# A change to a kernel

A Trainium2 kernel in Tile for eight cores. Each change is traced through the code before it is run; then its result is given, and at the end why.

## The inputs

From the reference program:

~~~python
kernel_name = 'mk_decoder_preln_d1_seqx_r4_6a5b68'
~~~

The reference program's inputs, by name, type and shape, before any split over the cores:

~~~text
x: bfloat16 [16, 256, 512]
ctx_2048: bfloat16 [16, 256, 512]
L0_attn_wq: bfloat16 [1024, 512]
L0_attn_wk: bfloat16 [256, 512]
L0_attn_wv: bfloat16 [128, 512]
L0_attn_wo: bfloat16 [512, 512]
L0_attn_lambda_q1: bfloat16 [16]
L0_attn_lambda_k1: bfloat16 [16]
L0_attn_lambda_q2: bfloat16 [16]
L0_attn_lambda_k2: bfloat16 [16]
L0_ffn_gate_w: bfloat16 [8, 512]
L0_ffn_w_gate: bfloat16 [8, 512, 352]
L0_ffn_w_up: bfloat16 [8, 512, 352]
L0_ffn_w_down: bfloat16 [8, 352, 512]
L0_ffn_sw_gate: bfloat16 [512, 1408]
L0_ffn_sw_up: bfloat16 [512, 1408]
L0_ffn_sw_down: bfloat16 [1408, 512]
L0_ffn_shared_gate_w: bfloat16 [512, 1]
~~~

## The kernel

This version passes the check below. Parts that the changes do not touch are left out, as marked.

~~~python
import math
import numpy as np
import concourse.bass as bass
import concourse.tile as tile
from concourse import mybir
from concourse.libnrt import ArmIdentity, get_dma_mask_from_physical
F16 = mybir.dt.float16
F32 = mybir.dt.float32
BF = mybir.dt.bfloat16
ACT = mybir.ActivationFunctionType
ALU = mybir.AluOpType
U32 = mybir.dt.uint32
I32 = mybir.dt.int32
AX = mybir.AxisListType
BOUND = 60.0 * 60.0
LAMBDA_INIT = 0.8 - 0.6 * math.exp(-0.3 * 12)
def input_shard_spec():
    all8 = ("core_a", "core_b", "hbm")
    return {"x": (all8, None, None), "ctx_2048": (all8, None, None)}
def _tables():
    inv = 1.0 / 10000.0 ** (np.arange(0, 16, 2, dtype=np.float32) / 16)
    fr = np.arange(256, dtype=np.float32)[:, None] * inv[None]
# ... lines 23 to 33 left out
    return np.concatenate(
        [np.eye(128), tab[0], tab[1], np.tile(km, (4, 1)), np.tile(qm, (4, 1))], -1
    ).astype(np.float32)
class _Tracer:
    def __init__(self):
        self.events = set()
    def run(self, *gens):
        live = [[g, 0.0, None] for g in gens]
        now = 0.0
        while live:
            ready = [v for v in live if v[2] is None or v[2] in self.events]
            assert ready, [v[2] for v in live]
            for v in ready:
                if v[2] is not None:
                    v[1], v[2] = max(v[1], now), None
            v = min(ready, key=lambda v: v[1])
            now = max(now, v[1])
            try:
                c = next(v[0])
            except StopIteration:
                live.remove(v)
                continue
            if isinstance(c, float):
                v[1] += c
            else:
                v[2] = c
    def note(self, *key):
        self.events.add(key)
_PA = {}
def _core(node, logical):
    if not _PA:
        for k in range(512):
            a = ArmIdentity(k, n=512)
            _PA[a.node_id_4, a.logical] = a.pa
    return _PA[node, logical]
def kernel(tc, ins, outs):
    nc = tc.nc
    x_d, ctx_d = ins["x"], ins["ctx_2048"]
    const = nc.inline_tensor(_tables(), name="consts")
    CAP = 128
    NEXP = 8
    x1d = nc.dram_tensor("x1d", [4, 128, 512], F32)
    with tc.tile_pool(name="w", bufs=1) as wp, tc.tile_pool(name="s", bufs=1) as sp, tc.tile_pool(
        name="e", bufs=3
    ) as ep, tc.tile_pool(name="t", bufs=2) as tp, tc.tile_pool(name="pt", bufs=3) as ptp, tc.tile_pool(name="q", bufs=4) as qp, tc.tile_pool(
        name="r3", bufs=3
    ) as rp3, tc.tile_pool(name="p2", bufs=5) as pp2, tc.tile_pool(
        name="pm", bufs=8, space=bass.MemoryType.PSUM
    ) as psM:
        x_sb = [sp.tile([128, 512], BF, name=f"x_sb{t}", tag=f"xy{t}") for t in range(4)]
        xv = x_d[:, :, :].rearrange("b (t p) f -> p (b t) f", p=128)
        for t in range(2):
            nc.sync.dma_start(out=x_sb[t][:], in_=xv[:, t, :])
        cst = ptp.tile([128, 384], F32, name="cst", tag="pt")
        rope_t = wp.tile([128, 128], F32, name="rope_t")
        nc.sync.dma_start(out=cst[:, 0:128], in_=const[:, 0:128])
        nc.sync.dma_start(out=rope_t[:], in_=const[:, 128:256])
        nc.sync.dma_start(out=cst[:, 128:384], in_=const[:, 256:512])
        wnat = sp.tile([128, 15, 512], BF, name="wnat", tag="big")
        nc.sync.dma_start(out=wnat[:, 8:10], in_=ins["L0_attn_wk"][:, :].rearrange("(t p) f -> p t f", p=128))
        nc.sync.dma_start(out=wnat[:, 10:11], in_=ins["L0_attn_wv"][:, :].rearrange("(t p) f -> p t f", p=128))
        nc.sync.dma_start(out=wnat[:, 0:4], in_=ins["L0_attn_wq"][0:512, :].rearrange("(t p) f -> p t f", p=128))
        nc.sync.dma_start(out=wnat[:, 4:8], in_=ins["L0_attn_wq"][512:1024, :].rearrange("(t p) f -> p t f", p=128))
        for t in range(2, 4):
            nc.sync.dma_start(out=x_sb[t][:], in_=xv[:, t, :])
        nc.sync.dma_start(out=wnat[:, 11:15], in_=ins["L0_attn_wo"][:, :].rearrange("(t p) f -> p t f", p=128))
        ctx_sb = wp.tile([128, 4, 512], BF, name="ctx_sb")
        nc.sync.dma_start(out=ctx_sb[:], in_=ctx_d[:, :, :].rearrange("b (t p) f -> p (b t) f", p=128))
        lam = wp.tile([128, 4, 16], BF, name="lam")
        for i, n in enumerate(["q1", "k1", "q2", "k2"]):
            nc.sync.dma_start(out=lam[:, i, :], in_=ins["L0_attn_lambda_" + n][:].partition_broadcast(128))
        gw = sp.tile([8, 512], BF, name="gw", tag="xn3_0")
        nc.sync.dma_start(out=gw[:], in_=ins["L0_ffn_gate_w"][:, :])
        gT = wp.tile([128, 4, 9], BF, name="gT")
        nc.sync.dma_start(out=gT[:, :, 8:9], in_=ins["L0_ffn_shared_gate_w"][:, :].rearrange("(k p) o -> p k o", p=128))
        s_g = wp.tile([128, 4, 1408], BF, name="s_g")
        s_u = wp.tile([128, 4, 1408], BF, name="s_u")
        s_d = wp.tile([128, 11, 512], BF, name="s_d")
        nc.sync.dma_start(out=s_g[:], in_=ins["L0_ffn_sw_gate"][:, :].rearrange("(k p) f -> p k f", p=128))
        nc.sync.dma_start(out=s_u[:], in_=ins["L0_ffn_sw_up"][:, :].rearrange("(k p) f -> p k f", p=128))
        nc.sync.dma_start(out=s_d[:], in_=ins["L0_ffn_sw_down"][:, :].rearrange("(k p) f -> p k f", p=128))
        def load_expert(e):
            wgu = ep.tile([128, 2, 4, 384], BF, name="wgu")
            wdn = ep.tile([128, 3, 512], BF, name="wdn")
            nc.gpsimd.memset(wgu[:, :, :, 352:384], 0.0)
            nc.sync.dma_start(out=wgu[:, 0, :, 0:352], in_=ins["L0_ffn_w_gate"][e, :, :].rearrange("(k p) f -> p k f", p=128))
            nc.sync.dma_start(out=wgu[:, 1, :, 0:352], in_=ins["L0_ffn_w_up"][e, :, :].rearrange("(k p) f -> p k f", p=128))
            nc.sync.dma_start(out=wdn[:, 0:2], in_=ins["L0_ffn_w_down"][e, 0:256, :].rearrange("(k p) f -> p k f", p=128))
            nc.sync.dma_start(out=wdn[0:96, 2], in_=ins["L0_ffn_w_down"][e, 256:352, :])
            return wgu, wdn
        idb = wp.tile([128, 128], BF, name="idb")
        idh = wp.tile([128, 128], F16, name="idh")
        km = wp.tile([128, 4, 128], BF, name="km")
        qm = wp.tile([128, 2, 128], BF, name="qm")
# ... lines 128 to 131 left out
        mhalf = wp.tile([128, 1], F32, name="mhalf")
        nc.vector.memset(mhalf[:], -0.5)
        onesf = wp.tile([128, 1], F32, name="onesf")
        nc.vector.memset(onesf[:], 1.0)
        onesb = wp.tile([128, 128], F16, name="onesb")
        nc.gpsimd.memset(onesb[:], 1.0)
        before = wp.tile([128, 128], F16, name="before")
# ... lines 139 to 141 left out
        iota8 = wp.tile([128, 8], F32, name="iota8")
        iotas = wp.tile([128, NEXP * CAP], F16, name="iotas")
        nc.gpsimd.iota(iotas[:], pattern=[[1, NEXP * CAP]], base=0, channel_multiplier=0, allow_small_or_imprecise_dtypes=True)
        base8 = wp.tile([128, 8], F32, name="base8")
        nc.gpsimd.iota(iota8[:], pattern=[[1, 8]], base=0, channel_multiplier=0, allow_small_or_imprecise_dtypes=True)
        nc.gpsimd.iota(base8[:], pattern=[[CAP, 8]], base=0, channel_multiplier=0, allow_small_or_imprecise_dtypes=True)
        hsel = wp.tile([128, 4], BF, name="hsel")
        nc.gpsimd.memset(hsel[:], 0.0)
        for j in range(4):
            nc.gpsimd.memset(hsel[32 * j : 32 * j + 32, j : j + 1], 1.0)
        flag = wp.tile([128, 8], F32, name="flag")
        nc.vector.memset(flag[:], 0.0)
        kmax = wp.tile([4, 4], F32, name="kmax")
        lp = wp.tile([128, 2, 16], F32, name="lp")
        l12 = wp.tile([128, 2], F32, name="l12")
        nlam = wp.tile([128, 1], F32, name="nlam")
        def lambdas():
            nc.vector.tensor_tensor(lp[:], lam[:, 0:4:2, :], lam[:, 1:4:2, :], op=ALU.mult)
            nc.vector.tensor_reduce(l12[:], lp[:], axis=AX.X, op=ALU.add)
            nc.scalar.activation(l12[:], l12[:], ACT.Exp)
            nc.vector.tensor_tensor(nlam[:], l12[:, 1:2], l12[:, 0:1], op=ALU.subtract)
            nc.vector.tensor_scalar(nlam[:], nlam[:], -LAMBDA_INIT, 1.0 - LAMBDA_INIT, op0=ALU.add, op1=ALU.mult)
        def layernorm(dst, src, scale=1.0):
            st = tp.tile([128, 6], F32, name="st")
            mv = tp.tile([128, 2], F32, name="mv")
            rs = tp.tile([128, 1], F32, name="rs")
            nc.vector.bn_stats(st[:], src)
            nc.vector.bn_aggr(mv[:], st[:])
            nc.gpsimd.tensor_scalar(rs[:], mv[:, 1:2], 1e-5, None, op0=ALU.add)
            nc.gpsimd.tensor_tensor(rs[:], rs[:], mhalf[:], op=ALU.pow)
            if scale != 1.0:
                nc.gpsimd.tensor_scalar(rs[:], rs[:], scale, None, op0=ALU.mult)
            nc.vector.tensor_scalar(dst, src, mv[:, 0:1], rs[:], op0=ALU.subtract, op1=ALU.mult)
        def transpose_tok(dstT, src, tt, eng=None):
            p = psM.tile([128, 4, 128], F16, name="pm")
            for k in range(4):
                nc.tensor.transpose(p[:, k, :], src[:, k * 128 : (k + 1) * 128], idh[:])
            (eng or nc.scalar.copy)(dstT[:, :, tt * 128 : (tt + 1) * 128], p[:])
        wT = wp.tile([128, 4, 1408], BF, name="wT")
        woT = wp.tile([128, 4, 512], BF, name="woT")
        def tr_w(dst, t0, n, col0):
            for k in range(4):
                p = psM.tile([128, 512], BF, name="pm")
                for j in range(n):
                    nc.tensor.transpose(p[:, j * 128 : (j + 1) * 128], wnat[:, t0 + j, k * 128 : (k + 1) * 128], idb[:])
                o = dst[:, k, col0 : col0 + n * 128]
                if k % 2:
                    nc.scalar.copy(o, p[:, : n * 128])
                else:
                    nc.vector.tensor_copy(o, p[:, : n * 128])
        x1 = [sp.tile([128, 512], F32, name=f"x1_{t}") for t in range(4)]
        class Attention:
            def __init__(self, b):
                self.b = b
                self.qT = {}
                self.ready = set()
            def cs(self, qt, i):
                return rope_t[:, qt * 64 + i * 16 : qt * 64 + i * 16 + 16]
            def rope(self, ps, nh, c, s):
                t1 = rp3.tile([128, nh, 16], F16, name="rt1", tag="rt")
                t2 = rp3.tile([128, nh, 2, 8], F16, name="rt2", tag="rt")
                pv = ps.rearrange("p (h d) -> p h d", d=16)
                pr = ps.rearrange("p (h a d) -> p h a d", a=2, d=8)
                nc.vector.tensor_tensor(t1[:], pv, c.unsqueeze(1).to_broadcast([128, nh, 16]), op=ALU.mult)
                for a in range(2):
                    nc.vector.tensor_tensor(
                        t2[:, :, a, :], pr[:, :, 1 - a, :],
                        s[:, a * 8 : a * 8 + 8].unsqueeze(1).to_broadcast([128, nh, 8]), op=ALU.mult,
                    )
                return t1, t2[:].rearrange("p h a d -> p h (a d)")
            def q_proj(self, i):
                qpad = self.qpad[i] = sp.tile([128, 2, 8, 4, 32], F16, name=f"qpad{i}")
                nc.gpsimd.memset(qpad[:], 0.0)
                for qt in range(2):
                    ps = psM.tile([128, 512], F32, name="pm")
# ... lines 217 to 225 left out
            def prologue(self):
                b = self.b
                self.xnT = rp3.tile([128, 4, 256], F16, name="xnT", tag="xT")
                self.qpad = {}
                kpad = sp.tile([128, 2, 4, 4, 32], F16, name="kpad")
                self.kT = tp.tile([128, 4, 256], F16, name="kT")
                self.vaug = tp.tile([128, 2, 8, 17], F16, name="vaug")
# ... lines 233 to 235 left out
                xn = [tp.tile([128, 512], F16, name="xn") for qt in range(2)]
# ... lines 237 to 244 left out
                for qt in range(2):
                    ps = psM.tile([128, 512], F32, name="pm")
# ... lines 247 to 257 left out
                for qt in range(2):
                    p = psM.tile([128, 4, 128], F16, name="pm")
# ... lines 260 to 266 left out
            def q_transpose(self, s0):
                i, kvb = s0
                if s0 not in self.qT:
                    self.qT[s0] = qp.tile([128, 4, 256], F16, name="qT")
                for qt in range(2):
                    p = psM.tile([128, 4, 128], F16, name="pm")
                    for g in range(4):
                        nc.tensor.transpose(p[:, g, :], self.qpad[i][:, qt, kvb * 4 + g].rearrange("p j d -> p (j d)"), idh[:])
                    nc.scalar.copy(self.qT[s0][:, :, qt * 128 : qt * 128 + 128], p[:])
            def pass1(self, s0):
# ... lines 277 to 279 left out
                for qt in range(2):
                    nk = 128 * (qt + 1)
                    gpb = 512 // nk
                    for g0 in range(0, 4, gpb):
                        ps = [psM.tile([128, gpb, nk], F32, name="pm") for j in range(4)]
# ... lines 285 to 307 left out
            def pass2(self, s0):
# ... lines 309 to 312 left out
                def attend(rp, pts):
                    av = psM.tile([128, 2, 4, 2, 17], F32, name="pm")
                    for r2 in range(2):
                        pt = pts[r2]
                        for j in range(4):
                            kv = kvb * 4 + j
                            nc.tensor.matmul(av[:, 0, j, r2, :], pt[:, j, 0:128], self.vaug[:, 0, kv, :], start=True, stop=True)
                            nc.tensor.matmul(av[:, 1, j, r2, :], pt[:, j, 128:256], self.vaug[:, 0, kv, :], start=True, stop=False)
                            nc.tensor.matmul(av[:, 1, j, r2, :], pt[:, j, 256:384], self.vaug[:, 1, kv, :], start=False, stop=True)
                    avf = av[:].rearrange("p t j r d -> p (t j r) d")
                    rc = tp.tile([128, 16], F32, name="rc")
                    nc.vector.reciprocal(rc[:], avf[:, :, 16])
                    nc.vector.tensor_scalar(rc[:], rc[:], (1.0 - LAMBDA_INIT) if i == 0 else nlam[:], None, op0=ALU.mult)
                    nc.vector.tensor_tensor(
                        on[:, i, rp], avf[:, :, 0:16], rc[:].unsqueeze(2).to_broadcast([128, 16, 16]), op=ALU.mult,
                    )
                    if i == 1:
                        for qt in range(2):
                            a = [on[:, ii, rp, qt * 8 : qt * 8 + 8, :].rearrange("p (j r) d -> p j r d", r=2) for ii in range(2)]
                            nc.gpsimd.tensor_tensor(
                                self.o_tok[qt][:, kvb * 256 : kvb * 256 + 256].rearrange("p (j r d) -> p j r d", r=4, d=16)[:, :, rp * 2 : rp * 2 + 2, :],
                                a[0], a[1], op=ALU.add,
                            )
                late = []
                for rp in range(2):
                    pts = []
                    for r2 in range(2):
                        rr = rp * 2 + r2
                        pt = ptp.tile([128, 4, 384], F16, name="pt")
                        pts.append(pt)
                        for jp in range(2):
                            js = (jp * 2, jp * 2 + 1)
                            ps = [psM.tile([128, 384], F32, name="pm") for _ in js]
# ... lines 346 to 366 left out
            def start(self):
                self.o_tok = [tp.tile([128, 512], F16, name=f"o_tok{qt}") for qt in range(2)]
                self.on_t = [tp.tile([128, 2, 2, 16, 16], F16, name="on") for kvb in range(2)]
            def epilogue(self):
# ... lines 371 to 374 left out
                oT = rp3.tile([128, 4, 256], F16, name="oT", tag="xT")
# ... lines 376 to 378 left out
                for qt in range(2):
                    ps = psM.tile([128, 512], F32, name="pm")
# ... lines 381 to 386 left out
        def ctx_norms(tt):
            sq = tp.tile([128, 512], BF, name="sq", tag="a")
            nc.gpsimd.tensor_tensor(sq[:], ctx_sb[:, tt, :], ctx_sb[:, tt, :], op=ALU.mult)
            p = psM.tile([4, 512], F32, name="pm")
            nc.tensor.matmul(p[:], hsel[:], sq[:], start=True, stop=True)
            nc.vector.tensor_reduce(kmax[:, tt : tt + 1], p[:], axis=AX.X, op=ALU.max)
        def cross_prep(tt):
            xn2 = tp.tile([128, 512], F16, name="xn2", tag="xn")
            layernorm(xn2[:], x1[tt][:], 32.0**-0.5)
            vT = tp.tile([128, 4, 4, 33], BF, name="vT")
            nc.gpsimd.memset(vT[:, :, :, 32:33], 1.0)
            p = psM.tile([128, 4, 4, 32], BF, name="pm")
            for nt in range(4):
                nc.tensor.transpose(p[:, nt].rearrange("p j c -> p (j c)"), ctx_sb[:, tt, nt * 128 : nt * 128 + 128], idb[:])
            nc.vector.tensor_copy(vT[:, :, :, 0:32], p[:])
            return xn2, vT
        def cross_attention(tt, safe=False):
            xn2, vT = cross_prep(tt)
            yield 3.0
            if safe:
                mm = tp.tile([128, 4, 4, 32], F16, name="mm", tag="a")
                nc.gpsimd.memset(mm[:], 0.0)
                for jp in range(2):
                    for mt in range(4):
                        ps = [psM.tile([128, 512], F32, name="pm") for _ in range(2)]
                        for j2 in range(2):
                            j = jp * 2 + j2
                            nc.tensor.matmul(
                                ps[j2][:], xn2[32 * j : 32 * j + 32, mt * 128 : mt * 128 + 128], ctx_sb[32 * j : 32 * j + 32, tt, :],
                                start=True, stop=True, tile_position=(32 * j, 0),
                            )
                            nc.vector.tensor_reduce(mm[:, mt, j, 0:1], ps[j2][:], axis=AX.X, op=ALU.max, negate=True)
                p = psM.tile([128, 4, 128], F16, name="pm")
                for mt in range(4):
                    nc.tensor.transpose(p[:, mt, :], mm[:, mt].rearrange("p j c -> p (j c)"), idh[:])
                mrow = tp.tile([128, 4, 128], F16, name="mrow", tag="a")
                nc.scalar.copy(mrow[:], p[:])
            sq = tp.tile([128, 512], BF, name="sq", tag="a")
            nc.gpsimd.tensor_tensor(sq[:], xn2[:], xn2[:], op=ALU.mult)
            def check():
                p = psM.tile([4, 512], F32, name="pm")
                nc.tensor.matmul(p[:], hsel[:], sq[:], start=True, stop=True)
                qmax = tp.tile([4, 1], F32, name="qmax")
                nc.vector.tensor_reduce(qmax[:], p[:], axis=AX.X, op=ALU.max)
                nc.vector.tensor_scalar(flag[0:4, tt : tt + 1], qmax[:], kmax[:, tt : tt + 1], BOUND, op0=ALU.mult, op1=ALU.is_ge)
            retT = tp.tile([128, 4, 128], F16, name="retT")
            def attend(jp, p2s):
                av = psM.tile([128, 4, 2, 33], F32, name="pm")
                for j2 in range(2):
                    for mt in range(4):
                        for nt in range(4):
                            nc.tensor.matmul(
                                av[:, mt, j2, :], p2s[nt][:, j2, mt * 128 : mt * 128 + 128], vT[:, nt, jp * 2 + j2, :], start=nt == 0, stop=nt == 3
                            )
                rc = tp.tile([128, 4, 2], F32, name="rc2")
                nc.vector.reciprocal(rc[:], av[:, :, :, 32])
                nc.vector.tensor_tensor(
                    retT[:, :, jp * 64 : jp * 64 + 64].rearrange("p m (j c) -> p m j c", j=2), av[:, :, :, 0:32],
                    rc[:].unsqueeze(3).to_broadcast([128, 4, 2, 32]), op=ALU.mult,
                )
            late = [] if safe else [check]
            for jp in range(2):
                p2s = []
                for nt in range(4):
                    p2 = pp2.tile([128, 2, 512], BF, name="p2")
                    p2s.append(p2)
                    ps = [psM.tile([128, 512], F32, name="pm") for _ in range(2)]
                    if safe:
                        for j2 in range(2):
                            j = jp * 2 + j2
                            nc.tensor.matmul(
                                ps[j2][:], onesb[32 * j : 32 * j + 32, :], mrow[32 * j : 32 * j + 32].rearrange("p a c -> p (a c)"),
                                start=True, stop=False, tile_position=(32 * j, 0),
                            )
                    for j2 in range(2):
                        j = jp * 2 + j2
                        nc.tensor.matmul(
                            ps[j2][:], ctx_sb[32 * j : 32 * j + 32, tt, nt * 128 : nt * 128 + 128], xn2[32 * j : 32 * j + 32, :],
                            start=not safe, stop=True, tile_position=(32 * j, 0),
                        )
                    for j2 in range(2):
                        nc.scalar.activation(p2[:, j2, :], ps[j2][:], ACT.Exp)
                    if late and nt:
                        late.pop()()
                    yield 1.2
                late.append(lambda jp=jp, p2s=p2s: attend(jp, p2s))
            yield 0.7
            late.pop()()
            yield 1.5
            p = psM.tile([128, 512], F16, name="pm")
            for mt in range(4):
                nc.tensor.transpose(p[:, mt * 128 : mt * 128 + 128], retT[:, mt, :], idh[:])
            nc.vector.tensor_tensor(x1[tt][:], x1[tt][:], p[:], op=ALU.add)
            yield 0.7
        class Ffn:
            def __init__(self, b):
                self.b = b
                self.w12 = sp.tile([128, 2, 2], F32, name=f"w12_{b}")
                self.sg = sp.tile([128, 2], F32, name=f"sg_{b}")
                self.oh = sp.tile([128, 2, 2, 8], F32, name=f"oh_{b}")
            def route(self, t2, sparse=True):
                b = self.b
                if t2 == 0:
                    self.xn3T = rp3.tile([128, 4, 256], F16, name="xn3T", tag="xT")
                    self.xn3 = [sp.tile([128, 512], F16, name=f"xn3_{i}") for i in range(2)]
                    self.sel = tp.tile([128, 2, 8], F16, name="sel")
                    if sparse:
                        self.put = sp.tile([128, 2, NEXP * CAP], F16, name="put")
                        self.take = [
                            sp.tile([128, 4, 256], F16, name=f"take{h}") if b == 0 else qp.tile([128, 4, 256], F16, name="qT") for h in range(2)
                        ]
                xn3T, xn3, sel = self.xn3T, self.xn3, self.sel
                oh, w12 = self.oh, self.w12
                layernorm(xn3[t2][:], x1[b * 2 + t2][:])
                yield 3.0
                transpose_tok(xn3T, xn3[t2], t2, nc.vector.tensor_copy)
                yield 1.0
                ps = psM.tile([128, 9], F32, name="pm")
                for k in range(4):
                    nc.tensor.matmul(ps[:], xn3T[:, k, t2 * 128 : t2 * 128 + 128], gT[:, k, :], start=k == 0, stop=k == 3)
                lg = tp.tile([128, 9], F32, name="lg")
                nc.vector.tensor_copy(lg[:], ps[:])
                m8 = tp.tile([128, 8], F32, name="m8")
                nc.vector.max(m8[:], lg[:, 0:8])
                mi = tp.tile([128, 8], U32, name="mi")
                nc.vector.max_index(mi[:], m8[:], lg[:, 0:8])
                mf = tp.tile([128, 2], F32, name="mf")
# ... lines 514 to 516 left out
                )
                nc.vector.tensor_tensor(sel[:, t2], oh[:, t2, 0], oh[:, t2, 1], op=ALU.add)
                d = tp.tile([128, 3], F32, name="d")
                nc.vector.tensor_tensor(d[:, 0:2], m8[:, 0:2], m8[:, 1::-1], op=ALU.subtract)
                nc.vector.tensor_copy(d[:, 2:3], lg[:, 8:9])
                nc.scalar.activation(d[:], d[:], ACT.Tanh, scale=0.5)
                nc.vector.tensor_scalar(w12[:, t2], d[:, 0:2], 1.0, 0.25, op0=ALU.add, op1=ALU.mult)
                nc.vector.tensor_scalar(self.sg[:, t2 : t2 + 1], d[:, 2:3], 1.0, 0.25, op0=ALU.add, op1=ALU.mult)
                tr.note("route", b, t2)
                if not sparse:
                    return
                yield 2.5
                ps = psM.tile([128, 8], F32, name="pm")
                nc.tensor.matmul(ps[:], before[:], sel[:, t2], start=True, stop=t2 == 0)
                if t2:
                    nc.tensor.matmul(ps[:], onesb[:], sel[:, 0], start=False, stop=True)
                off = tp.tile([128, 8], F32, name="off")
                nc.vector.tensor_tensor(off[:], ps[:], base8[:], op=ALU.add)
                pr = tp.tile([128, 2, 8], F32, name="pr")
                nc.vector.tensor_tensor(pr[:], oh[:, t2], off[:].unsqueeze(1).to_broadcast([128, 2, 8]), op=ALU.mult)
                sl = tp.tile([128, 2], F32, name="sl")
                nc.vector.tensor_reduce(sl[:], pr[:], axis=AX.X, op=ALU.add)
                wa = [sp.tile([128, NEXP * CAP], F16, name=f"wa{k}") for k in range(2)]
                for k in range(2):
                    nc.vector.tensor_scalar(wa[k][:], iotas[:], sl[:, k : k + 1], w12[:, t2, k : k + 1], op0=ALU.is_equal, op1=ALU.mult)
                nc.vector.tensor_tensor(wa[0][:], wa[0][:], wa[1][:], op=ALU.add)
                nc.vector.tensor_scalar(self.put[:, t2], wa[0][:], 0.0, None, op0=ALU.is_gt)
                yield 4.0
                for h in range(2):
                    p = psM.tile([128, 4, 128], F16, name="pm")
# ... lines 547 to 550 left out
                if t2 == 1:
                    tot = tp.tile([128, 8], F32, name="tot")
                    nc.vector.tensor_tensor(tot[:], ps[:], sel[:, 1], op=ALU.add)
                    mx = tp.tile([128, 1], F32, name="mx")
                    nc.vector.tensor_reduce(mx[:], tot[:], axis=AX.X, op=ALU.max)
                    nc.vector.tensor_scalar(flag[:, 4 + b : 5 + b], mx[:], CAP + 0.5, None, op0=ALU.is_ge)
            def gather(self):
                xgT = self.xgT = sp.tile([128, 4, NEXP * CAP], F16, name="xgT", tag="big")
                for h in range(2):
                    for k in range(4):
                        p = psM.tile([128, 512], F32, name="pm")
                        for t2 in range(2):
                            nc.tensor.matmul(
                                p[:], self.xn3[t2][:, k * 128 : k * 128 + 128], self.put[:, t2, h * 512 : h * 512 + 512], start=t2 == 0, stop=t2 == 1
                            )
                        if k % 2:
                            nc.vector.tensor_copy(xgT[:, k, h * 512 : h * 512 + 512], p[:])
                        else:
                            nc.scalar.copy(xgT[:, k, h * 512 : h * 512 + 512], p[:])
                        yield 0.8
                tr.note("gather", self.b)
            def act(self, ps, n, dst):
                th = tp.tile([128, 512], F32, name="th")
                nc.scalar.activation(th[:, :n], ps[0][:, :n], ACT.Tanh, scale=0.5)
                a = tp.tile([128, 512], BF, name="a")
                nc.vector.scalar_tensor_tensor(a[:, :n], th[:, :n], 1.0, ps[0][:, :n], op0=ALU.add, op1=ALU.mult)
                nc.vector.tensor_tensor(dst, a[:, :n], ps[1][:, :n], op=ALU.mult)
            def shared(self, t2):
                b = self.b
                hs = tp.tile([128, 11, 128], BF, name="hs")
                for t0 in range(0, 11, 4):
                    n = min(4, 11 - t0)
                    ps = [psM.tile([128, 512], F32, name="pm") for _ in range(2)]
                    for w, sw in enumerate((s_g, s_u)):
                        for j in range(n):
                            for k in range(4):
                                nc.tensor.matmul(
                                    ps[w][:, j * 128 : j * 128 + 128], sw[:, k, (t0 + j) * 128 : (t0 + j) * 128 + 128],
                                    self.xn3T[:, k, t2 * 128 : t2 * 128 + 128], start=k == 0, stop=k == 3,
                                )
                    self.act(ps, n * 128, hs[:, t0 : t0 + n, :].rearrange("p a c -> p (a c)"))
                    yield 2.6
                x = x1[b * 2 + t2]
                acc = psM.tile([128, 512], F32, name="pm")
                for t in range(11):
                    nc.tensor.matmul(acc[:], hs[:, t, :], s_d[:, t, :], start=t == 0, stop=t == 10)
                nc.vector.scalar_tensor_tensor(x[:], acc[:], self.sg[:, t2 : t2 + 1], x[:], op0=ALU.mult, op1=ALU.add)
                yield 1.5
            def experts(self, order):
                self.yx = [sp.tile([128, 4, 512], BF, name="yx", tag=f"qpad{i}") for i in range(2)]
                def up(e):
                    if e not in held:
                        held[e] = load_expert(e)
                    wgu = held[e][0]
                    ps = [psM.tile([128, 512], F32, name="pm") for _ in range(2)]
                    for w in range(2):
                        for t in range(3):
                            for k in range(4):
                                nc.tensor.matmul(
                                    ps[w][:, t * 128 : t * 128 + 128], wgu[:, w, k, t * 128 : t * 128 + 128], self.xgT[:, k, e * CAP : (e + 1) * CAP],
                                    start=k == 0, stop=k == 3,
                                )
                    h = rp3.tile([128, 3, 128], BF, name="h")
                    self.act(ps, 384, h[:].rearrange("p a c -> p (a c)"))
                    return h
                def down(e, h):
                    wdn = held[e][1]
                    acc = psM.tile([128, 512], F32, name="pm")
                    for t in range(3):
                        cols = 128 if t < 2 else 96
                        nc.tensor.matmul(acc[:], h[:cols, t, :], wdn[:cols, t, :], start=t == 0, stop=t == 2)
                    nc.scalar.copy(self.yx[e // 4][:, e % 4, :], acc[:])
                prev = None
                for e in order:
                    h = up(e)
                    yield 1.8
                    if prev is not None:
                        down(*prev)
                        yield 0.8
                    prev = e, h
                tr.note("up", self.b)
                yield 0.5
                down(*prev)
                yield 0.7
            def final(self, order):
                b = self.b
                for t2 in range(2):
                    acc = psM.tile([128, 512], F32, name="pm")
                    for n, e in enumerate(order):
                        nc.tensor.matmul(acc[:], self.take[e // 4][:, e % 4, t2 * 128 : t2 * 128 + 128], self.yx[e // 4][:, e % 4, :], start=n == 0, stop=n == 7)
                    nc.vector.tensor_tensor(ys[b * 2 + t2][:], acc[:], x1[b * 2 + t2][:], op=ALU.add)
                    yield 1.5
                tr.note("final", b)
            def dense(self):
                b = self.b
                cw = tp.tile([128, 2, 8], F32, name="cw")
                for t2 in range(2):
                    nc.vector.tensor_scalar(cw[:, t2], self.oh[:, t2, 0], self.w12[:, t2, 0:1], None, op0=ALU.mult)
                    nc.vector.scalar_tensor_tensor(cw[:, t2], self.oh[:, t2, 1], self.w12[:, t2, 1:2], cw[:, t2], op0=ALU.mult, op1=ALU.add)
                for e in range(8):
                    wgu, wdn = load_expert(e)
                    hh = [rp3.tile([128, 256], BF, name="h") for t in range(3)]
                    for t in range(3):
                        ps = [psM.tile([128, 512], F32, name="pm") for _ in range(2)]
                        for w in range(2):
                            for k in range(4):
                                nc.tensor.matmul(
                                    ps[w][:, 0:256], wgu[:, w, k, t * 128 : t * 128 + 128], self.xn3T[:, k, :], start=k == 0, stop=k == 3
                                )
                        self.act(ps, 256, hh[t][:])
                    for t2 in range(2):
                        x = x1[b * 2 + t2]
                        acc = psM.tile([128, 512], F32, name="pm")
                        for t in range(3):
                            cols = 128 if t < 2 else 96
                            nc.tensor.matmul(acc[:], hh[t][:cols, t2 * 128 : t2 * 128 + 128], wdn[:cols, t, :], start=t == 0, stop=t == 2)
                        nc.vector.scalar_tensor_tensor(
                            x[:] if e < 7 else ys[b * 2 + t2][:], acc[:], cw[:, t2, e : e + 1], x[:], op0=ALU.mult, op1=ALU.add
                        )
                yield 1.0
        held = {}
        ys = {}
        tr = _Tracer()
        A = [Attention(0), Attention(1)]
        F = [Ffn(0), Ffn(1)]
        st = [(0, 0), (0, 1), (1, 0), (1, 1)]
        stages = [(A[b], t) for b in range(2) for t in st]
        fwd, rev = list(range(8)), list(range(7, -1, -1))
        def setup():
            p = psM.tile([128, 4, 8], BF, name="pm")
            for k in range(4):
                nc.tensor.transpose(p[:, k, :], gw[:, k * 128 : (k + 1) * 128], idb[0:8, 0:8])
            nc.vector.tensor_copy(gT[:, :, 0:8], p[:])
            for tt in range(4):
                ctx_norms(tt)
                yield 1.5
        def query_stream():
            yield from A[0].prologue()
            lambdas()
            yield from A[0].q_proj(1)
            tr.note("q", 0, 1)
            yield "max", 2
            yield from A[1].prologue()
            yield from setup()
            yield "maxed", 3
            yield from A[1].q_proj(1)
            tr.note("q", 1, 1)
        def max_stream():
            prev = None
            for n, (at, t) in enumerate(stages):
                if n == 0:
                    yield "q", 0, 0
                    at.q_transpose(t)
                    yield 2.0
                tr.note("max", n)
                for m, c in enumerate(at.pass1(t)):
                    yield c
                    if m == 1 and prev is not None:
                        prev[0].q_transpose(prev[1])
                        tr.note("maxed", n - 1)
                    if m == 3 and n + 1 < 8:
                        if n >= 3:
                            yield "exp", n - 3
                        nat, nt = stages[n + 1]
                        yield "q", nat.b, nt[0]
                        nat.q_transpose(nt)
                prev = at, t
            yield 2.0
            prev[0].q_transpose(prev[1])
            tr.note("maxed", 7)
        def exp_stream():
            for n, (at, t) in enumerate(stages):
                if t == st[0]:
                    at.start()
                yield "maxed", n
                yield 1.5
                yield from at.pass2(t)
                tr.note("exp", n)
                if t == st[3]:
                    yield from at.epilogue()
        def cross_stream():
            for b in range(2):
                yield "x1", b
                for t2 in range(2):
                    yield from cross_attention(b * 2 + t2)
                    tr.note("x2", b, t2)
        def route_stream():
            for b in range(2):
                for t2 in range(2):
                    yield "x2", b, t2
                    yield from F[b].route(t2)
                if b == 1:
                    yield "up", 0
                yield from F[b].gather()
        def ffn_stream():
            for b in range(2):
                for t2 in range(2):
                    yield "route", b, t2
                    if t2 == 0:
                        for t in range(b * 2, b * 2 + 2):
                            ys[t] = sp.tile([128, 512], BF, name=f"y{t}", tag=f"xy{t}")
                    yield from F[b].shared(t2)
                yield "gather", b
                yield "maxed", 7
                if b == 1:
                    for e in range(5):
                        held.pop(e)
                yield from F[b].experts(rev if b else fwd)
                yield from F[b].final(rev if b else fwd)
        tr.run(query_stream(), max_stream(), exp_stream(), cross_stream(), route_stream(), ffn_stream())
        fs = wp.tile([128, 1], F32, name="fs")
        nc.vector.tensor_reduce(fs[:], flag[:], axis=AX.X, op=ALU.add)
        pf = psM.tile([1, 1], F32, name="pm")
        nc.tensor.matmul(pf[:], fs[:], onesf[:], start=True, stop=True)
        fi = wp.tile([1, 1], I32, name="fi")
        nc.vector.tensor_copy(fi[:], pf[:])
        rv = nc.values_load(fi[0:1, 0:1], min_val=0, max_val=1024)
        with tc.If(rv > 0):
            for tt in range(4):
                nc.sync.dma_start(out=x1[tt][:], in_=x1d[tt, :, :])
                tr.run(cross_attention(tt, safe=True))
            for b in range(2):
                for g in (F[b].route(0, False), F[b].route(1, False), F[b].shared(0), F[b].shared(1), F[b].dense()):
                    tr.run(g)
        land = [nc.dram_tensor(f"land{t}", [8, 128, 512], BF) for t in range(4)]
        ov = outs[0][:, :, :].rearrange("(r b) (t p) f -> p r (b t) f", b=2, p=128)
        inc = 0
        for lg in range(1, 8):
            inc += bin(get_dma_mask_from_physical(_core(0, lg).phys, _core(0, 0).phys)).count("1")
        with tc.collective(replica_groups=[list(range(8))], shared_outs=[l[:, :, :] for l in land], sems=4) as cc:
            for t in range(4):
                for arm in tc.SwitchCoreId([mybir.EngineType.Pool, mybir.EngineType.SP], n=512):
                    rank = arm.logical % 8
                    if rank == 0:
                        if t == 0:
                            cc.wait_entry_barrier(synchronizes=[l[:, :, :] for l in land])
                        nc.sync.dma_start(out=ov[:, 0, t, :], in_=ys[t][:])
                        cc.wait_inc(cc.sems[t], inc, acquire=[land[t][:, :, :]])
                        nc.sync.dma_start(out=ov[:, 1:8, t, :], in_=land[t][1:8].rearrange("r p f -> p r f"))
                    else:
                        to = _core(arm.node_id_4, arm.logical - rank)
                        cc.remote_dma(
                            land[t][rank], ys[t][:], remote_sem=cc.sems[t], pid=to.pnc, routing_id=to.rid,
                            dma_engine_mask=get_dma_mask_from_physical(arm.pa.phys, to.phys),
                        )
~~~

## The check

Each version is built for the chip and then run in the instruction-level simulator with its race detector on. The run must end, and the outputs must be finite and agree with the reference within bounds. A version can fail by a data race, a semaphore race, a deadlock, NaN or inf, wrong values, a read of memory that it has not written, or a refusal by the build. The simulator fills memory that was never written with NaN and refuses most reads of bytes that still belong to an earlier tile. Tile gives a tile its slot at its first write; tiles of one tag take their slots in the order in which the code first writes them, while other ready work may be reordered; a deadlock over slots is found when the kernel is built.

## Change 1, to the kernel above

~~~diff
--- before.py
+++ after.py
@@ -37,10 +37,13 @@
 class _Tracer:
     def __init__(self):
         self.events = set()
-    def run(self, *gens):
-        live = [[g, 0.0, None] for g in gens]
+        self.live = []
+    def add(self, *gens):
+        self.live += [[g, 0.0, None] for g in gens]
+    def run(self, until=None):
+        live = self.live
         now = 0.0
-        while live:
+        while live and until not in self.events:
             ready = [v for v in live if v[2] is None or v[2] in self.events]
             assert ready, [v[2] for v in live]
             for v in ready:
@@ -112,14 +115,16 @@
         nc.sync.dma_start(out=s_g[:], in_=ins["L0_ffn_sw_gate"][:, :].rearrange("(k p) f -> p k f", p=128))
         nc.sync.dma_start(out=s_u[:], in_=ins["L0_ffn_sw_up"][:, :].rearrange("(k p) f -> p k f", p=128))
         nc.sync.dma_start(out=s_d[:], in_=ins["L0_ffn_sw_down"][:, :].rearrange("(k p) f -> p k f", p=128))
-        def load_expert(e):
-            wgu = ep.tile([128, 2, 4, 384], BF, name="wgu")
-            wdn = ep.tile([128, 3, 512], BF, name="wdn")
+        def load_weights(wgu, wdn, e):
             nc.gpsimd.memset(wgu[:, :, :, 352:384], 0.0)
             nc.sync.dma_start(out=wgu[:, 0, :, 0:352], in_=ins["L0_ffn_w_gate"][e, :, :].rearrange("(k p) f -> p k f", p=128))
             nc.sync.dma_start(out=wgu[:, 1, :, 0:352], in_=ins["L0_ffn_w_up"][e, :, :].rearrange("(k p) f -> p k f", p=128))
             nc.sync.dma_start(out=wdn[:, 0:2], in_=ins["L0_ffn_w_down"][e, 0:256, :].rearrange("(k p) f -> p k f", p=128))
             nc.sync.dma_start(out=wdn[0:96, 2], in_=ins["L0_ffn_w_down"][e, 256:352, :])
+        def load_expert(e):
+            wgu = ep.tile([128, 2, 4, 384], BF, name="wgu")
+            wdn = ep.tile([128, 3, 512], BF, name="wdn")
+            load_weights(wgu, wdn, e)
             return wgu, wdn
         idb = wp.tile([128, 128], BF, name="idb")
         idh = wp.tile([128, 128], F16, name="idh")
@@ -149,7 +154,7 @@
         nc.gpsimd.memset(hsel[:], 0.0)
         for j in range(4):
             nc.gpsimd.memset(hsel[32 * j : 32 * j + 32, j : j + 1], 1.0)
-        flag = wp.tile([128, 8], F32, name="flag")
+        flag = wp.tile([128, 2, 4], F32, name="flag")
         nc.vector.memset(flag[:], 0.0)
         kmax = wp.tile([4, 4], F32, name="kmax")
         lp = wp.tile([128, 2, 16], F32, name="lp")
@@ -428,7 +433,7 @@
                 nc.tensor.matmul(p[:], hsel[:], sq[:], start=True, stop=True)
                 qmax = tp.tile([4, 1], F32, name="qmax")
                 nc.vector.tensor_reduce(qmax[:], p[:], axis=AX.X, op=ALU.max)
-                nc.vector.tensor_scalar(flag[0:4, tt : tt + 1], qmax[:], kmax[:, tt : tt + 1], BOUND, op0=ALU.mult, op1=ALU.is_ge)
+                nc.vector.tensor_scalar(flag[0:4, tt // 2, tt % 2 : tt % 2 + 1], qmax[:], kmax[:, tt : tt + 1], BOUND, op0=ALU.mult, op1=ALU.is_ge)
             retT = tp.tile([128, 4, 128], F16, name="retT")
             def attend(jp, p2s):
                 av = psM.tile([128, 4, 2, 33], F32, name="pm")
@@ -488,7 +493,9 @@
                 b = self.b
                 if t2 == 0:
                     self.xn3T = rp3.tile([128, 4, 256], F16, name="xn3T", tag="xT")
-                    self.xn3 = [sp.tile([128, 512], F16, name=f"xn3_{i}") for i in range(2)]
+                    self.xn3 = [
+                        sp.tile([128, 512], F16, name=f"xn3_{i}") if sparse else tp.tile([128, 512], F16, name="xn3", tag="xn") for i in range(2)
+                    ]
                     self.sel = tp.tile([128, 2, 8], F16, name="sel")
                     if sparse:
                         self.put = sp.tile([128, 2, NEXP * CAP], F16, name="put")
@@ -553,7 +560,7 @@
                     nc.vector.tensor_tensor(tot[:], ps[:], sel[:, 1], op=ALU.add)
                     mx = tp.tile([128, 1], F32, name="mx")
                     nc.vector.tensor_reduce(mx[:], tot[:], axis=AX.X, op=ALU.max)
-                    nc.vector.tensor_scalar(flag[:, 4 + b : 5 + b], mx[:], CAP + 0.5, None, op0=ALU.is_ge)
+                    nc.vector.tensor_scalar(flag[:, b, 2:3], mx[:], CAP + 0.5, None, op0=ALU.is_ge)
             def gather(self):
                 xgT = self.xgT = sp.tile([128, 4, NEXP * CAP], F16, name="xgT", tag="big")
                 for h in range(2):
@@ -628,6 +635,8 @@
                         down(*prev)
                         yield 0.8
                     prev = e, h
+                    if e == order[4]:
+                        tr.note("middle", self.b)
                 tr.note("up", self.b)
                 yield 0.5
                 down(*prev)
@@ -647,8 +656,11 @@
                 for t2 in range(2):
                     nc.vector.tensor_scalar(cw[:, t2], self.oh[:, t2, 0], self.w12[:, t2, 0:1], None, op0=ALU.mult)
                     nc.vector.scalar_tensor_tensor(cw[:, t2], self.oh[:, t2, 1], self.w12[:, t2, 1:2], cw[:, t2], op0=ALU.mult, op1=ALU.add)
+                wf = wT[:].rearrange("p a c -> p (a c)")
+                wgu = wf[:, 0:3072].rearrange("p (a k c) -> p a k c", a=2, k=4)
+                wdn = wf[:, 3072:4608].rearrange("p (t c) -> p t c", t=3)
                 for e in range(8):
-                    wgu, wdn = load_expert(e)
+                    load_weights(wgu, wdn, e)
                     hh = [rp3.tile([128, 256], BF, name="h") for t in range(3)]
                     for t in range(3):
                         ps = [psM.tile([128, 512], F32, name="pm") for _ in range(2)]
@@ -753,43 +765,62 @@
                 yield "gather", b
                 yield "maxed", 7
                 if b == 1:
+                    tr.note("attended")
                     for e in range(5):
                         held.pop(e)
                 yield from F[b].experts(rev if b else fwd)
                 yield from F[b].final(rev if b else fwd)
-        tr.run(query_stream(), max_stream(), exp_stream(), cross_stream(), route_stream(), ffn_stream())
-        fs = wp.tile([128, 1], F32, name="fs")
-        nc.vector.tensor_reduce(fs[:], flag[:], axis=AX.X, op=ALU.add)
-        pf = psM.tile([1, 1], F32, name="pm")
-        nc.tensor.matmul(pf[:], fs[:], onesf[:], start=True, stop=True)
-        fi = wp.tile([1, 1], I32, name="fi")
-        nc.vector.tensor_copy(fi[:], pf[:])
-        rv = nc.values_load(fi[0:1, 0:1], min_val=0, max_val=1024)
-        with tc.If(rv > 0):
-            for tt in range(4):
-                nc.sync.dma_start(out=x1[tt][:], in_=x1d[tt, :, :])
-                tr.run(cross_attention(tt, safe=True))
-            for b in range(2):
-                for g in (F[b].route(0, False), F[b].route(1, False), F[b].shared(0), F[b].shared(1), F[b].dense()):
-                    tr.run(g)
-        land = [nc.dram_tensor(f"land{t}", [8, 128, 512], BF) for t in range(4)]
+        tr.add(query_stream(), max_stream(), exp_stream(), cross_stream(), route_stream(), ffn_stream())
+        def fallback(b):
+            fs = tp.tile([128, 1], F32, name="fs")
+            nc.vector.tensor_reduce(fs[:], flag[:, b], axis=AX.X, op=ALU.add)
+            pf = psM.tile([1, 1], F32, name="pm")
+            nc.tensor.matmul(pf[:], fs[:], onesf[:], start=True, stop=True)
+            fi = tp.tile([1, 1], I32, name="fi")
+            nc.vector.tensor_copy(fi[:], pf[:])
+            rv = nc.values_load(fi[0:1, 0:1], min_val=0, max_val=1024)
+            with tc.If(rv > 0):
+                gens = []
+                for tt in (b * 2, b * 2 + 1):
+                    nc.sync.dma_start(out=x1[tt][:], in_=x1d[tt, :, :])
+                    gens.append(cross_attention(tt, safe=True))
+                gens += [F[b].route(0, False), F[b].route(1, False), F[b].shared(0), F[b].shared(1), F[b].dense()]
+                for g in gens:
+                    for _ in g:
+                        pass
         ov = outs[0][:, :, :].rearrange("(r b) (t p) f -> p r (b t) f", b=2, p=128)
         inc = 0
         for lg in range(1, 8):
             inc += bin(get_dma_mask_from_physical(_core(0, lg).phys, _core(0, 0).phys)).count("1")
-        with tc.collective(replica_groups=[list(range(8))], shared_outs=[l[:, :, :] for l in land], sems=4) as cc:
-            for t in range(4):
+        def send(cc, land, ts):
+            for n, t in enumerate(ts):
                 for arm in tc.SwitchCoreId([mybir.EngineType.Pool, mybir.EngineType.SP], n=512):
                     rank = arm.logical % 8
                     if rank == 0:
-                        if t == 0:
+                        if n == 0:
                             cc.wait_entry_barrier(synchronizes=[l[:, :, :] for l in land])
                         nc.sync.dma_start(out=ov[:, 0, t, :], in_=ys[t][:])
-                        cc.wait_inc(cc.sems[t], inc, acquire=[land[t][:, :, :]])
-                        nc.sync.dma_start(out=ov[:, 1:8, t, :], in_=land[t][1:8].rearrange("r p f -> p r f"))
                     else:
                         to = _core(arm.node_id_4, arm.logical - rank)
                         cc.remote_dma(
-                            land[t][rank], ys[t][:], remote_sem=cc.sems[t], pid=to.pnc, routing_id=to.rid,
+                            land[n][rank], ys[t][:], remote_sem=cc.sems[n], pid=to.pnc, routing_id=to.rid,
                             dma_engine_mask=get_dma_mask_from_physical(arm.pa.phys, to.phys),
                         )
+        def receive(cc, land, ts):
+            for n, t in enumerate(ts):
+                for arm in tc.SwitchCoreId([mybir.EngineType.Pool, mybir.EngineType.SP], n=512):
+                    if arm.logical % 8 == 0:
+                        cc.wait_inc(cc.sems[n], inc, acquire=[land[n][:, :, :]])
+                        nc.sync.dma_start(out=ov[:, 1:8, t, :], in_=land[n][1:8].rearrange("r p f -> p r f"))
+        tr.run(until=("attended",))
+        fallback(0)
+        for b in range(2):
+            land = [nc.dram_tensor(f"land{b}_{n}", [8, 128, 512], BF) for n in range(2)]
+            with tc.collective(replica_groups=[list(range(8))], shared_outs=[l[:, :, :] for l in land], sems=2) as cc:
+                send(cc, land, (b * 2, b * 2 + 1))
+                if b == 0:
+                    tr.run(until=("middle", 1))
+                receive(cc, land, (b * 2, b * 2 + 1))
+            if b == 0:
+                tr.run()
+                fallback(1)
~~~

### Trace

1. The hunks in order.
   - `_Tracer`: `live` becomes a member, `add` fills it, and `run(until)` can stop early.
   - `load_weights`: split out of `load_expert`, filling any `wgu`/`wdn` it is given.
   - `flag`: [128, 8] becomes [128, 2, 4]; the writes in `check` and `route` are re-indexed.
   - `route`: with `sparse=False`, `xn3` comes from pool `t`, tag "xn" (2 slots).
   - `experts`: notes "middle" after `order[4]`.
   - `dense`: expert weights go into views of `wT` instead of pool `e`.
   - `ffn_stream`: notes "attended" before the experts of batch 1.
   - Tail: `fallback(b)` holds a per-batch `If`; `fs` and `fi` move to pool `t`; each batch gets a collective with `land{b}_{n}` and 2 semaphores; `send` and `receive` are separate loops.

2. Tracer: does the early stop work? `note("attended")` adds `("attended",)`, which matches `until=("attended",)`. With `until=None`, `None not in self.events` is always true, so a plain `run()` drains the rest. `now` restarts at 0.0, which affects order only. The test happens at the loop head, after a full `next()`. The stop therefore comes at the yield after the note, not at the note itself. This matters in step 7.

3. Flag indices. For tt = 0..3 the writes go to (0,0), (0,1), (1,0), (1,1), rows 0:4. The capacity flag goes to `flag[:, b, 2:3]`. Column 3 stays at the memset zero. `flag[:, b]` is [128, 4], reduced over X to [128, 1]. Everything read has been written. Batch 0's values are emitted before the stop, because "attended" follows `yield "gather", 1`, which follows all of cross and route. Closed.

4. Views of `wT`. One partition holds 4*1408 = 5632 elements. `wgu` takes 0..3071 = 2*4*384, and `wdn` takes 3072..4607 = 3*512; both fit. `memset` fills columns 352:384, and the DMAs fill 0:352, `wdn[:, 0:2]` and `wdn[0:96, 2]`. The matmul reads `wdn[:cols]` with 96 rows at t = 2, so no unwritten row is read. Does anything still need `wT` as attention weights? Both prologues and `q_proj` calls precede "x1", 1 and hence "gather", 1. Reloading for each e is a write after read on the same tile, which Tile orders. Closed.

5. `xn3` in tag "xn". In `fallback(0)` the tag is first written by xn2 for tt = 0, then xn2 for tt = 1, then xn3[0] and xn3[1]. Each xn2 is finished when its generator ends, and there are two slots for two xn3 tiles. Closed. This also protects `sp` tiles `xn3_0/1`, whose batch 1 contents were already consumed by `gather`.

6. "xT" has 3 slots. `F[1].xn3T` is last read in `shared(1)` of batch 1, emitted before "attended". `F[0].xn3T` is re-created in the fallback and gets a slot without waiting on later code. The `take` tiles of batch 1 sit in pool `q`, which the fallback never touches. `yx` sits in the tags `qpad0` and `qpad1`, also untouched there. Closed.

7. What has been emitted when `run(until=("attended",))` returns? The resuming `next()` on `ffn_stream` runs `tr.note("attended")`, pops 0..4 from `held`, and enters `experts(rev)` with order 7, 6, 5, .... It runs `h = up(e)` for e = 7 and stops at `yield 1.8`. Expert 7 is still in `held`, so no load occurs. So `up(7)` is emitted, including `self.act(ps, 384, h[:]...)`, which writes `h = rp3.tile([128, 3, 128], BF, name="h")`. Its reader, `down(7, h)`, comes only after `up(6)`, when the tracer resumes. That is inside batch 0's collective, after `fallback(0)`.

8. Question: does `fallback(0)` need the slot of that open `h`? `dense` has `hh = [rp3.tile([128, 256], BF, name="h") for t in range(3)]`. Pool `r3` has `bufs=3`. Is the tag shared? A name without a tag serves as the tag here: `x1_{t}` in `sp` with `bufs=1` needs four separate slots from one list expression, and `take` of batch 1 borrows "qT" by name. So the `h` of `up` and the three `hh` share the tag "h" with 3 slots.

9. Slots by hand at e = 0 in `dense`. Batch 0's eight `h` tiles were all read by their `down` calls before `final(0)`, so they are released. `h(7)` of batch 1 holds one slot and two are free. t = 0 writes hh[0] into the first free slot, and t = 1 writes hh[1] into the second. t = 2 writes hh[2] and needs a third. hh[0] and hh[1] are read only by the matmuls `acc[:], hh[t][:cols, ...]`, which follow the whole t loop. The accumulation cannot end without hh[2]: for each t2 the group uses t = 0, 1, 2, and t2 = 1 reads hh[0] again. Neither slot can free before hh[2] exists. The only other release is that of `h(7)`, which waits for `down(7)`.

10. Could `down(7)` be scheduled earlier? Its `acc = psM.tile([128, 512], F32, name="pm")` is first written after every "pm" tile of the fallback in code order, and tiles of one tag are first written in code order. The fallback's "pm" tiles include the `acc` of `dense`, which lies behind hh[2]. In addition, an `If` body is scheduled as one unit, with nothing from outside interleaved. So hh[2] waits for `down(7)`, and `down(7)` waits for tiles behind hh[2]. Whether the branch is taken at run time is irrelevant, because slots are assigned when the kernel is built.

11. Why the earlier layout had no such wait: its `If` came after `tr.run(...)` had drained every stream, so no `h` was open and three `hh` fitted three slots. In the new text `fallback(1)` also follows a full `tr.run()`, so only `fallback(0)` is caught.

12. The collective. Each semaphore gets `inc` from the seven senders, and rank 0 waits once on each of two semaphores. `land[n][1:8]` is written by ranks 1..7, and the acquire precedes the read. `ov` index t runs 0, 1 and then 2, 3. "middle" is noted after `up(3)`, and the stop falls at the next yield. Nothing found here comes before the slot cycle.

13. Operands. The reduce of `flag[:, b]` and the matmul of `fs` with `onesf` are the earlier operands with smaller shapes, and `pf` is evacuated by VectorE, which may read PSUM. `fs` and `fi` add a few bytes, so no space sum is needed.

14. Weighing: the slot cycle over tag "h" holds on every schedule and arises while the kernel is built, before any simulated value or race. The lines left out of `route` do not change the "h" slots, since both the tile calls and their readers are printed. The forecast is a deadlock over slots, in the third `hh` of `dense` inside `fallback(0)`.

Verdict before the run: it deadlocks (chance of passing: 5 in 100).

### Result

The version deadlocked.

~~~text
concourse.bass_interp.DeadlockException: Deadlock detected!
Tile wdn_6938 (needed by I-6942, InstDMACopy from kernel.py::122) is waiting for a slot of tag 'wdn' (without tag= or offset=, a tile's tag is its name) of pool 'e' (bufs=3); all of that tag's slots are held by wdn_3729, wdn_3822, wdn_3894.
Tile wgu_6981 (needed by I-6983, InstMemset from kernel.py::119) is waiting for a slot of tag 'wgu' (without tag= or offset=, a tile's tag is its name) of pool 'e' (bufs=3); all of that tag's slots are held by wgu_3728, wgu_3821, wgu_6937.
Tile h_5271 (needed by I-4482, BassTileConditionalBlock from kernel.py::782) is waiting for a slot of tag 'h' (without tag= or offset=, a tile's tag is its name) of pool 'r3' (bufs=3); only 1 of that tag's slots is held (by h_4456), but this control-flow block can't start until as many are free as its body uses.
If the tiles on a line above must be live at the same time, raise bufs= for their tag or give some of them another tag.
Core 0, ins I-5773, BassTileSwitchBlock from kernel.py::797 deadlocked waiting for instruction I-5764, InstTensorScalarPtr from kernel.py::679 to complete in instruction I-5773
Core 0, ins I-6350, BassTileSwitchBlock from kernel.py::797 deadlocked waiting for instruction I-5769, InstTensorScalarPtr from kernel.py::679 to complete in instruction I-6350
Core 0, ins I-6350, BassTileSwitchBlock from kernel.py::797 deadlocked waiting for instruction I-6057, InstRemoteDMAHostgenTriggerAnt from kernel.py::805 to start in instruction I-6350
Core 0, ins I-6350, BassTileSwitchBlock from kernel.py::797 deadlocked waiting for instruction I-6334, InstRemoteDMAHostgenTriggerAnt from kernel.py::805 to start in instruction I-6350
Core 0, ins I-6350, BassTileSwitchBlock from kernel.py::797 deadlocked waiting for instruction I-5982, InstRemoteDMAHostgenTriggerAnt from kernels/tile_own_d87
~~~

## Trying a fix

Steps 7 to 10 found this fault. `h_4456` is the open `h` of `up(7)`, and `h_5271` belongs to the `If` of `fallback(0)`, which needs all three slots. The `wgu` and `wdn` lines follow from the withheld `down(7)`. A repair must stop the tracer before `up(7)`.

~~~diff
--- before.py
+++ after.py
@@ -767,4 +767,5 @@
                 if b == 1:
                     tr.note("attended")
+                    yield 0.0
                     for e in range(5):
                         held.pop(e)
~~~

The stop now falls at the new yield, before `experts` of batch 1 starts, so no `h` is open and three `hh` fit three slots. `wgu` and `wdn` of experts 5 to 7 stay held, but the fallback uses views of `wT`. The stop at "middle" precedes only switches without pool tiles. What remains is a hidden fault in the two collectives, or in a left-out tile, which the deadlock kept from running. Chance of passing: 80 in 100.

The patched version failed with a semaphore race.

~~~text
concourse.bass_interp.WorkerRaceCondition: Worker process crashed during simulation: 1 (exit code 1)
Worker 1 raised bass_rust.SemaphoreRace: Pool (I-5744) waits for semaphore $255 monotonic_255 >= 16, which can be met by core 0 (I-5737) (incremented it to 2), core 4 (I-5737) (incremented it to 4), core 7 (I-5737) (incremented it to 6), core 6 (I-5737) (incremented it to 8), core 2 (I-5737) (incremented it to 10), core 5 (I-5737) (incremented it to 12), core 3 (I-5737) (incremented it to 14), core 1 (I-5737) (incremented it to 16) and also by core 4 (I-5737) (incremented it to 4), core 7 (I-5737) (incremented it to 6), core 6 (I-5737) (incremented it to 8), core 2 (I-5737) (incremented it to  [cut]
~~~

### A second try, on top of the first

The slot fault is gone; a semaphore race that it hid now shows. On worker 1, Pool I-5744 waits for `$255` >= 16, the eight cores' I-5737 at 2 each, likely the first collective's entry barrier. The second list lacks core 0 and is cut before its replacement, likely a signal of the second collective. `for b in range(2)` around `tc.collective` opens two, so a core past its own barrier may finish its part and signal entry again. That says nothing of core 0: the first signals' arrival at one core does not order their arrival at another. A repair must order the second round after every first wait or have only one round on this counter. One collective with four `land` tensors and four semaphores has one round and keeps the early send.

~~~diff
--- before.py
+++ after.py
@@ -795,9 +795,9 @@
             inc += bin(get_dma_mask_from_physical(_core(0, lg).phys, _core(0, 0).phys)).count("1")
         def send(cc, land, ts):
-            for n, t in enumerate(ts):
+            for t in ts:
                 for arm in tc.SwitchCoreId([mybir.EngineType.Pool, mybir.EngineType.SP], n=512):
                     rank = arm.logical % 8
                     if rank == 0:
-                        if n == 0:
+                        if t == 0:
                             cc.wait_entry_barrier(synchronizes=[l[:, :, :] for l in land])
                         nc.sync.dma_start(out=ov[:, 0, t, :], in_=ys[t][:])
@@ -805,23 +805,23 @@
                         to = _core(arm.node_id_4, arm.logical - rank)
                         cc.remote_dma(
-                            land[n][rank], ys[t][:], remote_sem=cc.sems[n], pid=to.pnc, routing_id=to.rid,
+                            land[t][rank], ys[t][:], remote_sem=cc.sems[t], pid=to.pnc, routing_id=to.rid,
                             dma_engine_mask=get_dma_mask_from_physical(arm.pa.phys, to.phys),
                         )
         def receive(cc, land, ts):
-            for n, t in enumerate(ts):
+            for t in ts:
                 for arm in tc.SwitchCoreId([mybir.EngineType.Pool, mybir.EngineType.SP], n=512):
                     if arm.logical % 8 == 0:
-                        cc.wait_inc(cc.sems[n], inc, acquire=[land[n][:, :, :]])
-                        nc.sync.dma_start(out=ov[:, 1:8, t, :], in_=land[n][1:8].rearrange("r p f -> p r f"))
+                        cc.wait_inc(cc.sems[t], inc, acquire=[land[t][:, :, :]])
+                        nc.sync.dma_start(out=ov[:, 1:8, t, :], in_=land[t][1:8].rearrange("r p f -> p r f"))
         tr.run(until=("attended",))
         fallback(0)
-        for b in range(2):
-            land = [nc.dram_tensor(f"land{b}_{n}", [8, 128, 512], BF) for n in range(2)]
-            with tc.collective(replica_groups=[list(range(8))], shared_outs=[l[:, :, :] for l in land], sems=2) as cc:
+        land = [nc.dram_tensor(f"land{t}", [8, 128, 512], BF) for t in range(4)]
+        with tc.collective(replica_groups=[list(range(8))], shared_outs=[l[:, :, :] for l in land], sems=4) as cc:
+            for b in range(2):
                 send(cc, land, (b * 2, b * 2 + 1))
                 if b == 0:
                     tr.run(until=("middle", 1))
                 receive(cc, land, (b * 2, b * 2 + 1))
-            if b == 0:
-                tr.run()
-                fallback(1)
+                if b == 0:
+                    tr.run()
+                    fallback(1)
~~~

Each core now takes part in one entry round, so no later signal can replace one of the eight that make 16. The four tensors and four semaphores are those of the passing kernel, each semaphore awaited once by rank 0. The new risk is `fallback(1)`: its `values_load` and `If` now stand inside the collective and may be refused there. The core switches already inside it speak for acceptance. Chance of passing: 80 in 100.

The patched version passed the check.

The run agrees with the reading of one entry round and accepts `fallback(1)` inside the collective; the patched version was not run on a chip. The patch cures both faults and gives up the collective per batch. "The `wgu` and `wdn` lines follow from the withheld `down(7)`" is wrong for `wgu_6981`, which needs `up(6)` to free a slot. "A repair must stop the tracer before `up(7)`" is too strict: another tag for the three `hh` of `dense` would also end that wait. "After every first wait" is too narrow: order after the increments counted by each wait would also do.

## Why change 1 failed

Here the Tile `If` of `fallback(0)` starts only when tag "h" has as many slots free as its body uses, all three. The message states this, and it holds at build time whether or not the branch is taken. The passing kernel drained every stream with `tr.run(...)` before its only `If`, so no `h` was open across it.

The first patched run showed a second fault. A wait for a count is safe from another core's further increment only if that increment is ordered after the wait or after the increments that it counted. Completing an entry barrier on one core gives neither for another core's wait, so a second collective on the same counter races unless something else gives one of them. The passing kernel had one collective and so one entry round. That the replacing increment is an entry signal of the second collective is inferred: the message is cut before it names the increment, and the pass with a single collective agrees.

On a chip. The build stops while the instructions are being ordered, so no program exists and nothing reaches a chip.

The trace in hindsight. The forecast of a slot deadlock was right. Step 7 decided it with the stop at `yield 1.8`, and step 9's count gave 1 slot held and 2 free. Step 14 is false in "in the third `hh` of `dense`": the conditional block itself waits and writes no `hh` first. Steps 9 and 10 share this picture, as in step 10's "hh[2] waits for `down(7)`". The message settles step 8's question about the tag. Step 4 leans on left-out lines of `prologue` and `q_proj` for readers of `wT`. Step 12 counted the semaphores inside each collective but did not compare the entry signals of the two, where the second fault lay. Step 13's "with smaller shapes" holds for the reduce only: `fs` and `onesf` keep their shapes.

To carry over. When a generator schedule is stopped on an event and a Tile `If` is emitted at the stop, find the yield where it really stops and list the tiles written before it but read after it. Then compare each tag's remaining slots with what the block's body uses. When one collective becomes two, also ask on every core what orders the second round of entry signals after the first wait, or after the increments that this wait counts.
